# A change to a kernel

A Trainium2 kernel in Tile for eight cores. Each change is traced through the code before it is run; then its result is given, and at the end why.

## The kernel

This version passes the check below.

~~~python
import ml_dtypes
import numpy as np
import concourse.bass as bass
from concourse import mybir
ALLC = ("core_a", "core_b", "hbm")
F32 = mybir.dt.float32
BF = mybir.dt.bfloat16
F16 = mybir.dt.float16
AL = mybir.AluOpType
AF = mybir.ActivationFunctionType
AX = mybir.AxisListType
def input_shard_spec():
    return {
        "L0_attn_dt_bias": (ALLC,),
        "L0_attn_A_log": (ALLC,),
        "L0_attn_D": (ALLC,),
        "L0_attn_norm_weight": (ALLC,),
        "L0_attn_out_proj_w": (None, ALLC),
    }
def _consts():
    P = 128
    i = np.arange(P)
    ident = np.eye(P, dtype=np.float32)
    tri = (i[:, None] <= i[None, :]).astype(np.float32)
    low = (i[:, None] > i[None, :]).astype(np.float32)
    tau = (i % 32) // 4
    hh = i % 4
    live = tau < 4
    m01 = -((tau % 2 == 1) & live).astype(np.float32)
    m2 = 0 * m01
    mA = (tau < 2).astype(np.float32)
    mB = ((tau >= 2) & live).astype(np.float32)
    dA = np.stack([mA * (hh == h) for h in range(4)], 1)
    dB = np.stack([mB * (hh == h) for h in range(4)], 1)
    emask = (i[:, None] // 16 == np.arange(8)[None, :]).astype(np.float32)
    cols = np.concatenate([m01[:, None], m2[:, None], mA[:, None], mB[:, None], dA, dB], 1)
    sel = np.zeros((P, 4, 64), np.float32)
    for p in range(P):
        for c in range(4):
            sel[p, c, 16 * c + p % 16] = 1.0
    f = np.concatenate([tri, low, np.ones((P, P)), cols, np.full((P, 2), -0.5), np.full((P, 2), 0.5), emask, np.full((P, 4), -0.5)], 1).astype(np.float32)
    b = np.concatenate([ident, sel.reshape(P, 256), (i[:, None] % 64 == np.arange(64)[None, :]).astype(np.float32)], 1).astype(ml_dtypes.bfloat16)
    return f, b
def kernel(tc, ins, outs):
    nc = tc.nc
    GR = [list(range(8))]
    hid = ins["L0_attn_hidden_states"]
    win = ins["L0_attn_in_proj_w"]
    cw = ins["L0_attn_conv_w"]
    cbias = ins["L0_attn_conv_b"]
    wout = ins["L0_attn_out_proj_w"]
    out = outs[0]
    xf = hid.rearrange("b t d -> (b t) d")
    outf = out.rearrange("b (c R a) o -> b c R a o", c=4, R=8)
    from contextlib import ExitStack
    with ExitStack() as st:
        cst = st.enter_context(tc.sbuf_pool(name="cst", bufs=1))
        mid = st.enter_context(tc.sbuf_pool(name="mid", bufs=1))
        ps = st.enter_context(tc.psum_pool(name="ps", bufs=1))
        def mm(dtype=F32, n=512):
            return ps.tile([128, n], dtype, name="mm", tag="mm", bufs=2)
        flip = [0]
        def ep(dtype=F32, n=512):
            flip[0] = (flip[0] + 1) % 3
            return (mm, cp, cp)[flip[0]](dtype, n)
        def cp(dtype=F32, n=512):
            return ps.tile([128, n], dtype, name="cp", tag="cp", bufs=4)
        st.enter_context(tc.manual_schedule(engines={mybir.EngineType.Pool, mybir.EngineType.SP}))
        early = tc.sbuf_pool(name="early", bufs=1)
        wk = early.__enter__()
        cf, cb = _consts()
        cbt = cst.tile([128, cb.shape[1]], BF, name="cbt")
        xa = wk.tile([128, 8, 512], BF, name="xa")
        for c in range(4):
            (nc.sync if c % 2 == 0 else nc.scalar).dma_start(xa[:, 2 * c:2 * c + 2], xf[c * 256:(c + 1) * 256, :].rearrange("(c p) d -> p c d", p=128))
        nc.sync.dma_start(cbt[:], nc.inline_tensor(cb, name="cb_tab")[:])
        cft = cst.tile([128, cf.shape[1]], F32, name="cft")
        nc.gpsimd.dma_start(cft[:], nc.inline_tensor(cf, name="cf_tab")[:])
        dtb = cst.tile([128, 16], BF, name="dtb")
        nc.gpsimd.dma_start(dtb[:], ins["L0_attn_dt_bias"][:].unsqueeze(0).to_broadcast([128, 16]))
        alb = cst.tile([128, 16], BF, name="alb")
        nc.gpsimd.dma_start(alb[:], ins["L0_attn_A_log"][:].unsqueeze(0).to_broadcast([128, 16]))
        pid = nc.partition_id()
        prow = wk.tile([16, 512], BF, name="prow")
        prb = wk.tile([32, 128], BF, name="prb")
        wbc = cst.tile([128, 4, 256], BF, name="wbc")
        nc.sync.dma_start_transpose(wbc[:, :, 0:128], win[bass.ds(pid * 128 + 16384, 128), :])
        nc.sync.dma_start_transpose(wbc[:, :, 128:256], win[bass.ds(pid * 128 + 17408, 128), :])
        wdt = cst.tile([128, 4, 16], BF, name="wdt")
        nc.sync.dma_start_transpose(wdt[:], win[bass.ds(pid * 16 + 18432, 16), :])
        nc.gpsimd.dma_start(prow[8:9, :], cw[bass.ds(pid * 128 + 8192, 128)].rearrange("(t p) o k -> t (p o k)", p=128))
        nc.gpsimd.dma_start(prow[9:10, :], cw[bass.ds(pid * 128 + 9216, 128)].rearrange("(t p) o k -> t (p o k)", p=128))
        nc.gpsimd.dma_start(prow[0:8, :], cw[bass.ds(pid * 1024, 1024)].rearrange("(t p) o k -> t (p o k)", p=128))
        nc.gpsimd.dma_start(prb[0:8, :], cbias[bass.ds(pid * 1024, 1024)].rearrange("(t p) -> t p", p=128))
        nc.gpsimd.dma_start(prb[8:9, :], cbias[bass.ds(pid * 128 + 8192, 128)].unsqueeze(0))
        nc.gpsimd.dma_start(prb[9:10, :], cbias[bass.ds(pid * 128 + 9216, 128)].unsqueeze(0))
        nc.scalar.dma_start(prb[10:18, :], ins["L0_attn_norm_weight"][:].rearrange("(t p) -> t p", p=128))
        dsk = cst.tile([128, 16], BF, name="dsk")
        nc.scalar.dma_start(dsk[:], ins["L0_attn_D"][:].unsqueeze(0).to_broadcast([128, 16]))
        whs = cst.tile([128, 4, 1024], BF, name="whs")
        wgt = cst.tile([128, 4, 1024], BF, name="wgt")
        for q in range(2):
            nc.sync.dma_start_transpose(wgt[:, :, 512 * q:512 * q + 512], win[bass.ds(pid * 1024 + 512 * q, 512), :])
        for q in range(2):
            nc.sync.dma_start_transpose(whs[:, :, 512 * q:512 * q + 512], win[bass.ds(pid * 1024 + (8192 + 512 * q), 512), :])
        wo = cst.tile([128, 8, 512], BF, name="wo")
        nc.sync.dma_start_transpose(wo[:], wout[:, :])
        trif, lowf, onesf = (cft[:, k * 128:(k + 1) * 128] for k in range(3))
        col = lambda k: cft[:, 384 + k:385 + k]
        emask = cft[:, 400:408]
        neghalf = cft[:, 408:412]
        identb = cbt[:, 0:128]
        pair = cbt[:, 384:448]
        sel = cbt[:, 128:384].rearrange("p (c m) -> p c m", c=4)
        hst2 = mid.tile([128, 8, 2, 516], BF, name="hst2")
        nc.gpsimd.memset(hst2[:, :, :, 0:3], 0.0)
        hpb = wk.tile([128, 4, 516], BF, name="hpb")
        nc.gpsimd.memset(hpb[:, :, 0:3], 0.0)
        ars = []
        for b in range(2):
            ar = wk.tile([128, 16, 8, 4], F32, name=f"ar{b}")
            nc.gpsimd.memset(ar[:, :, 4:8], 0.0)
            ars.append(ar)
        xT = cst.tile([128, 4, 1024], BF, name="xT")
        def lnstats(srcs, act=False):
            n = len(srcs)
            mv = wk.tile([128, 2, 2], F32, name="mv", bufs=4)
            rs = wk.tile([128, 2], F32, name="rs", bufs=4)
            for j in range(1 if act else n):
                s6 = wk.tile([128, 6], F32, name="s6", bufs=2)
                nc.vector.bn_stats(s6[:], srcs[j])
                nc.vector.bn_aggr(mv[:, j], s6[:])
            if act:
                junk = wk.tile([128, 512], BF, name="junk", bufs=1)
                nc.scalar.activation(junk[:], srcs[1], AF.Copy, scale=1.0 / 512.0, accum_out=mv[:, 1, 0:1])
                nc.scalar.mul(rs[:, 0:1], mv[:, 1, 0:1], -1.0)
                nc.scalar.activation(junk[:], srcs[1], AF.Square, bias=rs[:, 0:1], accum_out=rs[:, 1:2])
                nc.scalar.mul(mv[:, 1, 1:2], rs[:, 1:2], 1.0 / 512.0)
            nc.vector.tensor_single_scalar(rs[:, 0:n], mv[:, 0:n, 1], 1e-5, op=AL.add)
            nc.gpsimd.tensor_tensor(rs[:, 0:n], rs[:, 0:n], neghalf[:, 0:n], AL.pow)
            return mv, rs
        def lnorm(srcs, stats, dsts, evac):
            mv, rs = stats
            res = []
            for j, src in enumerate(srcs):
                xn = wk.tile([128, 512], BF, name="xn", bufs=2)
                nc.vector.tensor_scalar(out=xn[:], in0=src, scalar1=mv[:, j, 0:1], scalar2=rs[:, j:j + 1],
                                        op0=AL.subtract, op1=AL.mult)
                pt = ep(BF, 512)
                for k in range(4):
                    nc.tensor.transpose(pt[:, k * 128:(k + 1) * 128], xn[:, k * 128:(k + 1) * 128], identb)
                evac(dsts[j], pt[:].rearrange("p (k t) -> p k t", k=4))
                res.append(xn)
            return res
        def lnapply(g):
            lnorm([xa[:, c] for c in (2 * g, 2 * g + 1)], lnst[g], [xT[:, :, c * 128:(c + 1) * 128] for c in (2 * g, 2 * g + 1)], nc.scalar.copy)
        lnst = {}
        lnst[0] = lnstats([xa[:, c] for c in (0, 1)])
        lnst[1] = lnstats([xa[:, c] for c in (2, 3)], True)
        lnapply(0)
        lnst[2] = lnstats([xa[:, c] for c in (4, 5)], True)
        lnapply(1)
        lnst[3] = lnstats([xa[:, c] for c in (6, 7)], True)
        pcol = cp()
        for m in range(2):
            for ab in range(2):
                for lo in range(2):
                    k = 2 * m + (lo ^ ab)
                    nc.tensor.matmul(pcol[64 * lo:64 * lo + 64, 20 * m + 10 * ab:20 * m + 10 * ab + 10],
                                     prow[0:10, :].rearrange("t (p k) -> t p k", k=4)[:, 64 * ab:64 * ab + 64, k], identb[0:10, 0:10], start=True, stop=True)
        nc.tensor.matmul(pcol[:, 40:58], prb[0:18, :], identb[0:18, 0:18], start=True, stop=True)
        for k in range(4):
            nc.tensor.matmul(pcol[:, 58 + 2 * k:60 + 2 * k], prow[0:10, :].rearrange("t (p k) -> t p k", k=4)[:, :, k], identb[0:10, 8:10], start=True, stop=True)
        pcf = cst.tile([128, 66], F32, name="pcf")
        nc.vector.tensor_copy(pcf[:], pcol[:, 0:66])
        cbf = lambda t: pcf[:, 40 + t:41 + t]
        nwf = lambda t: pcf[:, 50 + t:51 + t]
        dg = cst.tile([128, 8, 4, 64], BF, name="dg")
        dgb = wk.tile([128, 2, 4, 128], BF, name="dgb")
        def diags(eng, t):
            eng.tensor_tensor(dg[:, t], pair.unsqueeze(1).to_broadcast([128, 4, 64]),
                              pcf[:, 0:40].rearrange("p (k t) -> p t k", k=4)[:, t].unsqueeze(2).to_broadcast([128, 4, 64]), AL.mult)
        for t in range(2):
            for k in range(4):
                nc.vector.tensor_scalar(out=dgb[:, t, k], in0=identb, scalar1=pcf[:, 58 + 2 * k + t:59 + 2 * k + t], scalar2=None, op0=AL.mult)
        dcol = cst.tile([128, 8], F32, name="dcol")
        for s in range(2):
            nc.gpsimd.tensor_copy(dcol[64 * s:64 * s + 64], dsk[64 * s:64 * s + 64].rearrange("p (t s) -> p t s", s=2)[:, :, s])
        lnapply(2)
        lnapply(3)
        for t in range(8):
            diags(nc.gpsimd, t)
        dgd = cst.tile([128, 8, 128], BF, name="dgd")
        nc.gpsimd.tensor_tensor(dgd[:], identb.unsqueeze(1).to_broadcast([128, 8, 128]), dcol[:].unsqueeze(2).to_broadcast([128, 8, 128]), AL.mult)
        fx = cst.tile([128, 512], F32, name="fx")
        wf = xa[:, 0:4]
        nc.sync.dma_start_transpose(wf, ins["L0_ffn_W"][:, :])
        xo = xa[:, 6]
        for b in range(2):
            for c in range(4):
                nc.sync.dma_start(xo[64 * b + 16 * c:64 * b + 16 * c + 16],
                                  xf[bass.ds(pid * 16 + (b * 512 + c * 128), 16), :])
        fb = xa[:, 4]
        nc.sync.dma_start(fb, ins["L0_ffn_b"][:].unsqueeze(0).to_broadcast([128, 512]))
        fat = wk.tile([128, 2, 512], BF, name="fat")
        fA = fat[:, 0].rearrange("p (e k r) -> p e k r", e=8, k=4)
        nc.sync.dma_start(fat[:, 0].rearrange("p (e f) -> p e f", e=8), ins["L0_ffn_A"].rearrange("e (p k) r -> p e (k r)", k=4))
        fA2 = fat[:, 1].rearrange("p (k f) -> p k f", k=4)
        fB = xa[:, 5]
        nc.sync.dma_start(fB, ins["L0_ffn_B"].rearrange("e r o -> (e r) o"))
        fp = wk.tile([128, 8], BF, name="fp")
        nc.sync.dma_start(fp[:], ins["L0_ffn_p_scores"][:].unsqueeze(0).to_broadcast([128, 8]))
        def ffn_compute():
            nc.gpsimd.tensor_copy(fA2.rearrange("p k (e r) -> p e k r", e=8), fA)
            xoT = wk.tile([128, 4, 128], BF, name="xoT")
            xoT4 = wk.tile([128, 4, 128], BF, name="xoT4")
            (xn,) = lnorm([xo], lnstats([xo]), [xoT[:]], nc.vector.tensor_copy)
            pt = mm(BF, 512)
            for k in range(4):
                nc.tensor.transpose(pt[:, k * 128:(k + 1) * 128], xn[:].rearrange("p (q k) -> p k q", k=4)[:, k], identb)
            nc.vector.tensor_copy(xoT4[:], pt[:].rearrange("p (k t) -> p k t", k=4))
            pu = mm()
            for k in range(4):
                nc.tensor.matmul(pu[:, 0:128], fA2[:, k], xoT4[:, k], start=(k == 0), stop=(k == 3))
            fpf = wk.tile([128, 1], F32, name="fpf")
            fps = wk.tile([128, 8], F32, name="fps")
            nc.vector.tensor_tensor_reduce(fps[:], fp[:], emask, 1.0, 0.0, AL.mult, AL.add, fpf[:])
            uT = wk.tile([128, 128], BF, name="uT")
            nc.vector.tensor_scalar(out=uT[:], in0=pu[:, 0:128], scalar1=fpf[:], scalar2=None, op0=AL.mult)
            pz = mm()
            for k in range(4):
                nc.tensor.matmul(pz[:], xoT[:, k], wf[:, k], start=(k == 0), stop=(k == 3))
            z = xa[:, 7]
            nc.vector.tensor_tensor(z, pz[:], fb, AL.add)
            pm = mm()
            nc.tensor.matmul(pm[:], uT[:], fB, start=True, stop=True)
            msb = wk.tile([128, 512], BF, name="msb")
            nc.vector.tensor_copy(msb[:], pm[:])
            nrm = wk.tile([128, 4], F32, name="nrm")
            nc.vector.tensor_tensor_reduce(fx[:], z, z, 1.0, 0.0, AL.mult, AL.add, nrm[:, 0:1])
            nc.vector.tensor_tensor_reduce(fx[:], msb[:], msb[:], 1.0, 0.0, AL.mult, AL.add, nrm[:, 1:2])
            nc.gpsimd.tensor_tensor(nrm[:, 0:2], nrm[:, 0:2], cft[:, 398:400], AL.pow)
            nc.vector.tensor_single_scalar(nrm[:, 1:2], nrm[:, 1:2], 1e-6, op=AL.add)
            nc.vector.reciprocal(nrm[:, 2:3], nrm[:, 1:2])
            nc.vector.tensor_scalar(out=nrm[:, 0:1], in0=nrm[:, 0:1], scalar1=0.5, scalar2=nrm[:, 2:3], op0=AL.mult, op1=AL.mult)
            nc.vector.tensor_single_scalar(nrm[:, 3:4], nrm[:, 0:1], 1.0, op=AL.min)
            nc.vector.scalar_tensor_tensor(out=fx[:], in0=msb[:], scalar=nrm[:, 3:4], in1=z, op0=AL.mult, op1=AL.add)
            return nc.vector.tensor_tensor(fx[:], fx[:], xo, AL.add)
        aexp = cst.tile([128, 16], F32, name="aexp")
        nc.scalar.activation(aexp[:], alb[:], AF.Exp)
        dt = cst.tile([128, 8, 16], F32, name="dt")
        sdo = cst.tile([128, 8, 16], F32, name="sdo")
        dcy = cst.tile([128, 8, 16], F32, name="dcy")
        cdec = cst.tile([128, 8, 16], F32, name="cdec")
        dtw = cst.tile([128, 2, 16], F32, name="dtw")
        Ls = {}
        def decay_ar(b):
            ar = ars[b]
            av4 = av[:, 4 * b:4 * b + 4].rearrange("p c (i h) -> p (c i) h", h=4).unsqueeze(2).to_broadcast([128, 16, 2, 4])
            nc.vector.tensor_copy(ar[:, :, 0:2], av4)
            nc.vector.tensor_scalar(out=ar[:, :, 2:4], in0=av4, scalar1=-1.0, scalar2=None, op0=AL.mult)
            arc = ar[:].rearrange("p (c i) t h -> p c (i t h)", c=4)
            return arc
        def decay_rows(b, arc):
            pv = cp()
            for c in range(4):
                nc.tensor.matmul(pv[:, c * 128:(c + 1) * 128], arc[:, c], trif, start=True, stop=True)
            t0 = wk.tile([128, 512], F16, name="t0")
            nc.vector.tensor_copy(t0[:], pv[:])
            wv = wk.tile([128, 512], F16, name="wv")
            nc.vector.scalar_tensor_tensor(out=wv[:], in0=t0[:], scalar=col(0), in1=pv[:], op0=AL.mult, op1=AL.add)
            rh = cst.tile([128, 4, 4, 128], F16, name=f"rh{b}")
            for h in range(4):
                nc.vector.tensor_scalar(out=rh[:, :, h], in0=wv[:].rearrange("p (c l) -> p c l", c=4),
                                        scalar1=col(4 + h), scalar2=col(8 + h), op0=AL.mult, op1=AL.add)
            lh = cst.tile([128, 4, 128], F16, name=f"lh{b}")
            nc.vector.tensor_scalar(out=lh[:], in0=wv[:].rearrange("p (c l) -> p c l", c=4),
                                    scalar1=col(3), scalar2=col(2), op0=AL.mult, op1=AL.add)
            return lh, rh
        def decay_exps():
            pa = cp()
            avf = av[:].rearrange("p c h -> p (c h)")
            for n, mat in enumerate((trif, lowf, onesf)):
                nc.tensor.matmul(pa[:, 128 * n:128 * n + 128], mat, avf, start=True, stop=True)
            for n, dst in enumerate((sdo, dcy, cdec)):
                nc.scalar.activation(dst[:].rearrange("p c h -> p (c h)"), pa[:, 128 * n:128 * n + 128], AF.Exp)
            for b in range(2):
                nc.vector.tensor_tensor(dtw[:, b], dt[:, 4 * b], dcy[:, 4 * b], AL.mult)
        def decay_matrix(b, c):
            lh, rh = lr[b]
            L = mid.tile([128, 16, 128], BF, name="L", bufs=5)
            Ls[b, c] = L
            ng = L[:].bitcast(F16)
            for i in range(4):
                pg = ps.tile([128, 4, 128], F32, name="Y", tag="Y", bufs=2)
                nc.tensor.matmul(pg[:].rearrange("p h l -> p (h l)"), lh[32 * i:32 * i + 32, c], rh[32 * i:32 * i + 32, c].rearrange("p h l -> p (h l)"),
                                 start=True, stop=True)
                if i % 2 == 0:
                    nc.scalar.activation(ng[:, 4 * i:4 * i + 4], pg[:], AF.Relu, scale=-1.0)
                else:
                    nc.vector.tensor_scalar(out=ng[:, 4 * i:4 * i + 4], in0=pg[:], scalar1=-1.0, scalar2=0.0, op0=AL.mult, op1=AL.max)
            nc.scalar.activation(L[:], ng, AF.Exp, scale=-1.0)
        def inproj(w, wcol, b, pool=mm):
            pp = pool()
            for k in range(4):
                nc.tensor.matmul(pp[:], w[:, k, wcol:wcol + 128], xT[:, k, 512 * b:512 * b + 512], start=(k == 0), stop=(k == 3))
            return pp
        def stack(pp, slot):
            ev = (nc.scalar.copy, nc.vector.tensor_copy)[slot % 2]
            ev(hst2[0:64, slot, 0, 3:515], pp[0:64, :])
            ev(hst2[64:128, slot, 1, 3:515], pp[64:128, :])
            nc.gpsimd.tensor_copy(hst2[64:128, slot, 0, 2:514], hst2[0:64, slot, 0, 3:515])
            nc.gpsimd.tensor_copy(hst2[0:64, slot, 1, 2:514], hst2[64:128, slot, 1, 3:515])
        def conv(slot, t, pool=mm):
            pc = pool()
            for m in range(2):
                for ab in range(2):
                    nc.tensor.matmul(pc[64 * ab:64 * ab + 64, :], dg[:, t, 2 * m + ab], hst2[:, slot, ab, 2 * m:2 * m + 512],
                                     start=(m == 0), stop=(m == 1))
            return pc
        bcgall = [mid.tile([128, 8, 10, 128], BF, name=f"bcgall{b}", tag="big", bufs=2) for b in range(2)]
        def bc_in(b):
            for t in range(2):
                pp = inproj(wbc, 128 * t, b, ep)
                (nc.scalar.copy, nc.vector.tensor_copy)[t](hpb[:, 2 * b + t, 3:515], pp[:])
        def bc_conv(b):
            pcs = []
            for t in range(2):
                pc = ep()
                for k in range(4):
                    nc.tensor.matmul(pc[:], dgb[:, t, k], hpb[:, 2 * b + t, k:k + 512], start=(k == 0), stop=(k == 3))
                pcs.append(pc)
            return pcs
        def bc_gram(b, pcs):
            bt = wk.tile([128, 2, 512], BF, name="bt", bufs=2)
            bcg = wk.tile([128, 10, 128], BF, name="bcg", bufs=2)
            for t in range(2):
                nc.scalar.activation(bt[:, t], pcs[t][:], AF.Silu, bias=cbf(8 + t))
            pt = ep(BF, 512)
            for c in range(3):
                nc.tensor.transpose(pt[:, c * 128:(c + 1) * 128], bt[:, 0, c * 128:(c + 1) * 128], identb)
            nc.vector.tensor_copy(bcg[:, 0:3], pt[:, 0:384].rearrange("p (c n) -> p c n", c=3))
            pg = ep()
            for c in range(4):
                nc.tensor.matmul(pg[:, c * 128:(c + 1) * 128], bt[:, 0, c * 128:(c + 1) * 128], bt[:, 1, c * 128:(c + 1) * 128], start=True, stop=True)
            nc.vector.tensor_tensor(bcg[:, 3:7], pg[:].rearrange("p (c n) -> p c n", c=4), trif.unsqueeze(1).to_broadcast([128, 4, 128]), AL.mult)
            nc.vector.tensor_copy(bcg[:, 7:10], bt[:, 1, 128:512].rearrange("p (c n) -> p c n", c=3))
            return bcg
        hst = cst.tile([128, 8, 1024], BF, name="hst")
        gate = cst.tile([128, 8, 1024], BF, name="gate")
        def hs_in(b, t):
            pp = inproj(whs, 128 * t, b, ep if b == 0 else mm)
            stack(pp, t)
        def hs_conv(b, t):
            pc = conv(t, t, ep if b == 0 else mm)
            nc.scalar.activation(hst[:, t, 512 * b:512 * b + 512], pc[:], AF.Silu, bias=cbf(t))
        def gate_in(b, t):
            pp = inproj(wgt, 128 * t, b, ep if b == 0 else mm)
            nc.scalar.activation(gate[:, t, 512 * b:512 * b + 512], pp[:], AF.Silu)
        lr = {}
        bcgf = lambda g: g.rearrange("p a n -> p (a n)")
        with tc.collective(replica_groups=GR, shared_outs=[g[:] for g in bcgall], sems=2) as cc:
            pdt = cp()
            for c in range(8):
                for k in range(4):
                    nc.tensor.matmul(pdt[:, 16 * c:16 * c + 16], xT[:, k, 128 * c:128 * c + 128], wdt[:, k], start=(k == 0), stop=(k == 3))
            dtx = wk.tile([128, 8, 16], F32, name="dtx")
            nc.vector.tensor_tensor(dtx[:], pdt[:, 0:128].rearrange("p (c h) -> p c h", c=8), dtb[:].unsqueeze(1).to_broadcast([128, 8, 16]), AL.add)
            dab = wk.tile([128, 8, 16], F32, name="dab")
            nc.vector.scalar_tensor_tensor(out=dab[:], in0=dtx[:], scalar=-1.0, in1=dtx[:], op0=AL.mult, op1=AL.max)
            nc.scalar.activation(dab[:], dab[:], AF.Exp, scale=-1.0)
            dln = wk.tile([128, 8, 16], F32, name="dln")
            nc.scalar.activation(dln[:], dab[:], AF.Ln, bias=1.0)
            nc.vector.scalar_tensor_tensor(out=dt[:], in0=dtx[:], scalar=0.0, in1=dln[:], op0=AL.max, op1=AL.add)
            av = wk.tile([128, 8, 16], F32, name="av")
            nc.vector.tensor_tensor(av[:], dt[:], aexp[:].unsqueeze(1).to_broadcast([128, 8, 16]), AL.mult)
            nc.vector.tensor_scalar(out=av[:], in0=av[:], scalar1=-1.0, scalar2=-110.0, op0=AL.mult, op1=AL.max)
            bc_in(0)
            bc_in(1)
            pcs = [bc_conv(0), bc_conv(1)]
            rows = [decay_ar(0), decay_ar(1)]
            bcg = bc_gram(0, pcs[0])
            inc0 = cc.remote_dma_broadcast_einops(bcgall[0][:].rearrange("p g a n -> p g (a n)"), bcgf(bcg[:]),
                                                  remote_sem=cc.sems[0], repeat="R p f -> S p R f")
            lr[0] = decay_rows(0, rows[0])
            bcg = bc_gram(1, pcs[1])
            inc1 = cc.remote_dma_broadcast_einops(bcgall[1][:].rearrange("p g a n -> p g (a n)"), bcgf(bcg[:]),
                                                  remote_sem=cc.sems[1], repeat="R p f -> S p R f")
            lr[1] = decay_rows(1, rows[1])
            cc.wait_inc(cc.sems[0], inc0, acquire=[bcgall[0][:]])
            cc.wait_inc(cc.sems[1], inc1, acquire=[bcgall[1][:]])
        for t in range(4):
            gate_in(0, t)
        for t in range(4):
            hs_in(0, t)
        decay_exps()
        for c in range(2):
            decay_matrix(0, c)
            hs_in(0, 4 + 2 * c)
            hs_in(0, 5 + 2 * c)
        for t in range(4, 8):
            gate_in(0, t)
        for t in range(4):
            hs_conv(0, t)
        last = ffn_compute()
        for t in range(4, 8):
            hs_conv(0, t)
        with tc.issue_after(getattr(last, "ins", last)):
            for t in range(8):
                nc.vector.tensor_scalar(out=wo[:, t], in0=wo[:, t], scalar1=nwf(t), scalar2=None, op0=AL.mult)
        early.__exit__(None, None, None)
        wk2 = st.enter_context(tc.sbuf_pool(name="late", bufs=1, reuse_waits="tile"))
        own = wk2.tile([128, 512], BF, name="own")
        hd = lambda ap: ap.rearrange("p (j g) -> p g j", j=2)
        parts = [wk2.tile([128, 4, 512], BF, name=f"part{b}") for b in range(2)]
        St = {}
        Xd = {}
        Po = {}
        Xw = {}
        Sd = {}
        Yo = {}
        Xg = {}
        def lp(b, dtype=F32, n=512):
            return cp(dtype, n) if b == 0 else ep(dtype, n)
        def prep(b, c):
            G = bcgall[b]
            bc = 4 * b + c
            tok = slice(128 * bc, 128 * bc + 128)
            M = Ls[b, c]
            px = lp(b, BF, 1024)
            for t in range(8):
                nc.tensor.transpose(px[:, 128 * t:128 * t + 128], hst[:, t, tok], identb)
            xd = wk2.tile([128, 16, 64], BF, name="xd", bufs=2)
            Xd[b, c] = xd
            if c < 3:
                xw = wk2.tile([128, 16, 64], BF, name="xw")
                Xw[b, c] = xw
            nc.vector.tensor_tensor(xd[:], px[:].rearrange("p (h e) -> p h e", e=64),
                                    dt[:, bc].unsqueeze(2).to_broadcast([128, 16, 64]), AL.mult)
            if c == 0:
                nc.vector.tensor_tensor(xw[:], px[:].rearrange("p (h e) -> p h e", e=64),
                                        dtw[:, b].unsqueeze(2).to_broadcast([128, 16, 64]), AL.mult)
            elif c < 3:
                nc.gpsimd.tensor_tensor(xw[:], xd[:], dcy[:, bc].unsqueeze(2).to_broadcast([128, 16, 64]), AL.mult)
            nc.vector.tensor_tensor(M[:].rearrange("p (j g) l -> p j g l", j=2), M[:].rearrange("p (j g) l -> p j g l", j=2),
                                    G[:, :, 3 + c].unsqueeze(1).to_broadcast([128, 2, 8, 128]), AL.mult)
            if c < 3:
                if c > 0:
                    sd = wk2.tile([128, 8, 2, 64], BF, name="sd")
                    nc.gpsimd.tensor_tensor(sd[:], St[b, c][:].rearrange("p g (j e) -> p g j e", j=2),
                                            hd(cdec[:, bc]).unsqueeze(3).to_broadcast([128, 8, 2, 64]), AL.mult)
                    Sd[b, c] = sd
        def states(b, c):
            if c == 3:
                return
            G = bcgall[b]
            xw = Xw[b, c]
            Sn = wk2.tile([128, 8, 128], BF, name="S", bufs=2)
            for q in range(2):
                pst = lp(b)
                for g in range(4):
                    nc.tensor.matmul(pst[:, 128 * g:128 * g + 128], G[:, 4 * q + g, c],
                                     xw[:].rearrange("p (j g) e -> p g j e", j=2)[:, 4 * q + g], start=True, stop=True)
                dstS = Sn[:, 4 * q:4 * q + 4].rearrange("p g e -> p (g e)")
                if c > 0:
                    nc.vector.tensor_tensor(dstS, pst[:], Sd[b, c][:, 4 * q:4 * q + 4].rearrange("p g j e -> p (g j e)"), AL.add)
                else:
                    nc.scalar.copy(dstS, pst[:])
            St[b, c + 1] = Sn
        def yoff(b, c):
            if c == 0:
                return
            G = bcgall[b]
            bc = 4 * b + c
            S = St[b, c]
            yo = wk2.tile([128, 1024], BF, name="yo")
            Yo[b, c] = yo
            for q in range(2):
                py = lp(b)
                for g in range(4):
                    nc.tensor.matmul(py[:, 128 * g:128 * g + 128], G[:, 4 * q + g, 6 + c], S[:, 4 * q + g], start=True, stop=True)
                if b == 0 or q == 0:
                    nc.vector.tensor_tensor(
                        yo[:].rearrange("p (j g e) -> p g j e", j=2, g=8)[:, 4 * q:4 * q + 4],
                        py[:].rearrange("p (g j e) -> p g j e", g=4, j=2),
                        hd(sdo[:, bc])[:, 4 * q:4 * q + 4].unsqueeze(3).to_broadcast([128, 4, 2, 64]), AL.mult)
                else:
                    for g in range(4):
                        for j in range(2):
                            h = 8 * j + 4 * q + g
                            nc.scalar.mul(yo[:, 64 * h:64 * h + 64], py[:, 128 * g + 64 * j:128 * g + 64 * j + 64], sdo[:, bc, h:h + 1])
        def ystage(b, c):
            bc = 4 * b + c
            tok = slice(128 * bc, 128 * bc + 128)
            M, xd, yo = Ls[b, c], Xd[b, c], Yo.get((b, c))
            Ys = [ps.tile([128, 4, 128], F32, name="Y", tag="Y", bufs=2) for _ in range(2)]
            for i in range(8):
                nc.tensor.matmul(Ys[i // 4][:, i % 4], dgd[:, i], hst[:, i, tok], start=(i % 4 == 0), stop=False)
            for i in range(8):
                for s in range(2):
                    h = 2 * i + s
                    nc.tensor.matmul(Ys[i // 4][64 * s:64 * s + 64, i % 4], xd[:, h], M[:, h], start=False, stop=(c == 0 and i % 4 == 3))
            if c > 0:
                for i in range(8):
                    nc.tensor.matmul(Ys[i // 4][:, i % 4], yo[:, 128 * i:128 * i + 128], identb, start=False, stop=(i % 4 == 3))
            xg = wk2.tile([128, 8, 128], BF, name="xg", bufs=2)
            Xg[b, c] = xg
            for q in range(2):
                nc.vector.tensor_tensor(xg[:, 4 * q:4 * q + 4], Ys[q][:], gate[:, 4 * q:4 * q + 4, tok], AL.mult)
        def outp(b, c):
            xg = Xg[b, c]
            pgm = lp(b)
            for i in range(8):
                nc.tensor.matmul(pgm[:, 0:128], xg[:, i], xg[:, i], start=(i == 0), stop=(i == 7))
            po = lp(b)
            for i in range(8):
                nc.tensor.matmul(po[:], xg[:, i], wo[:, i], start=(i == 0), stop=(i == 7))
            Po[b, c] = pgm, po
        def evac(b, c):
            pgm, po = Po[b, c]
            gscr = wk2.tile([128, 128], F32, name="gscr")
            rr = wk2.tile([128, 2], F32, name="rr", bufs=2)
            nc.vector.tensor_tensor_reduce(gscr[:], pgm[:, 0:128], identb, 1.0, 0.0, AL.mult, AL.add, rr[:, 0:1])
            nc.vector.tensor_scalar(out=rr[:, 1:2], in0=rr[:, 0:1], scalar1=1.0 / 1024.0, scalar2=1e-5, op0=AL.mult, op1=AL.add)
            nc.gpsimd.tensor_tensor(rr[:, 1:2], rr[:, 1:2], col(12), AL.pow)
            nc.scalar.mul(parts[b][:, c], po[:], rr[:, 1:2])
        def scatter(cc, b, lo, hi, sem):
            recvp = recvps[b]
            inc = cc.remote_dma_broadcast_einops(recvp[:, lo:hi].rearrange("p c o -> p (c o)"), parts[b][:, lo:hi].rearrange("p c o -> p (c o)"),
                                                 remote_sem=sem, rearrange="R (S a) f -> S (R a) f")
            cc.wait_inc(sem, inc, acquire=[recvp[:, lo:hi]])
        def reduce(b, lo, hi):
            pr = cp()
            rows = slice(64 * b + 16 * lo, 64 * b + 16 * hi)
            for c in range(lo, hi):
                nc.tensor.matmul(pr[rows, :], sel[:, c, 16 * lo:16 * hi], recvps[b][:, c], start=(c == lo), stop=(c == hi - 1))
            nc.vector.tensor_tensor(own[rows], pr[rows], fx[rows], AL.add)
        def gather(cc, b, lo, hi, sem):
            rows = slice(64 * b + 16 * lo, 64 * b + 16 * hi)
            ev = every[rows]
            inc = cc.remote_dma_broadcast_einops(ev, own[rows], remote_sem=sem, repeat="R p f -> S p R f")
            cc.wait_inc(sem, inc, acquire=[ev])
        def store(b, c):
            (nc.sync if c % 2 == 0 or b == 0 else nc.scalar).dma_start(
                outf[b, c].rearrange("R a o -> a R o"), every[64 * b + 16 * c:64 * b + 16 * c + 16])
        recvps = [wk2.tile([128, 4, 512], BF, name=f"recvp{b}") for b in range(2)]
        def fill_a(c):
            if c == 0:
                for t in range(4):
                    hs_in(1, t)
                for t in range(4):
                    hs_conv(1, t)
            elif c == 1:
                decay_matrix(1, 0)
                decay_matrix(1, 1)
            else:
                for t in range(4 * c - 8, 4 * c - 4):
                    gate_in(1, t)
        def fill_b(c):
            if c == 0:
                decay_matrix(0, 2)
                decay_matrix(0, 3)
            elif c == 1:
                for t in range(4, 8):
                    hs_in(1, t)
                for t in range(4, 8):
                    hs_conv(1, t)
            elif c == 3:
                decay_matrix(1, 2)
                decay_matrix(1, 3)
        prep(0, 0)
        states(0, 0)
        for c in range(4):
            yoff(0, c)
            if c > 0:
                evac(0, c - 1)
            if c < 3:
                prep(0, c + 1)
            ystage(0, c)
            if c < 3:
                states(0, c + 1)
            fill_a(c)
            outp(0, c)
            fill_b(c)
        prep(1, 0)
        states(1, 0)
        ev = mid.tile([128, 8, 1280], BF, name="every", tag="big", bufs=2)
        every = ev[:, :, 0:512]
        with tc.collective(replica_groups=GR, shared_outs=[recvps[0][:], recvps[1][:], every], sems=6) as cc:
            evac(0, 3)
            scatter(cc, 0, 0, 4, cc.sems[0])
            for c in range(4):
                yoff(1, c)
                if c > 0:
                    evac(1, c - 1)
                if c < 3:
                    prep(1, c + 1)
                if c == 1:
                    reduce(0, 0, 4)
                if c == 2:
                    gather(cc, 0, 0, 4, cc.sems[1])
                    scatter(cc, 1, 0, 2, cc.sems[2])
                ystage(1, c)
                if c < 3:
                    states(1, c + 1)
                outp(1, c)
            evac(1, 3)
            reduce(1, 0, 2)
            gather(cc, 1, 0, 2, cc.sems[3])
            scatter(cc, 1, 2, 4, cc.sems[4])
            reduce(1, 2, 4)
            gather(cc, 1, 2, 4, cc.sems[5])
        for b in range(2):
            for c in range(4):
                store(b, c)
~~~

## The check

Each version is built for the chip and then run in the instruction-level simulator with its race detector on. The run must end, and the outputs must be finite and agree with the reference within bounds. A version can fail by a data race, a semaphore race, a deadlock, NaN or inf, wrong values, a read of memory that it has not written, or a refusal by the build. The simulator fills memory that was never written with NaN and refuses most reads of bytes that still belong to an earlier tile. Tile gives a tile its slot at its first write; tiles of one tag take their slots in the order in which the code first writes them, while other ready work may be reordered; a deadlock over slots is found when the kernel is built.

## Change 1, to the kernel above

~~~diff
--- before.py
+++ after.py
@@ -57,6 +57,7 @@
         cst = st.enter_context(tc.sbuf_pool(name="cst", bufs=1))
         mid = st.enter_context(tc.sbuf_pool(name="mid", bufs=1))
         ps = st.enter_context(tc.psum_pool(name="ps", bufs=1))
+        kp = tc.keep_in_program_order
         def mm(dtype=F32, n=512):
             return ps.tile([128, n], dtype, name="mm", tag="mm", bufs=2)
         flip = [0]
@@ -71,32 +72,34 @@
         cf, cb = _consts()
         cbt = cst.tile([128, cb.shape[1]], BF, name="cbt")
         xa = wk.tile([128, 8, 512], BF, name="xa")
-        for c in range(4):
-            (nc.sync if c % 2 == 0 else nc.scalar).dma_start(xa[:, 2 * c:2 * c + 2], xf[c * 256:(c + 1) * 256, :].rearrange("(c p) d -> p c d", p=128))
-        nc.sync.dma_start(cbt[:], nc.inline_tensor(cb, name="cb_tab")[:])
+        xload = lambda eng, c: eng.dma_start(xa[:, 2 * c:2 * c + 2], xf[c * 256:(c + 1) * 256, :].rearrange("(c p) d -> p c d", p=128))
+        xload(nc.sync, 0)
+        xload(nc.scalar, 1)
+        nc.scalar.dma_start(cbt[:], nc.inline_tensor(cb, name="cb_tab")[:])
+        xload(nc.gpsimd, 2)
+        xload(nc.gpsimd, 3)
         cft = cst.tile([128, cf.shape[1]], F32, name="cft")
+        dtb = cst.tile([128, 16], BF, name="dtb")
+        alb = cst.tile([128, 16], BF, name="alb")
+        dsk = cst.tile([128, 16], BF, name="dsk")
         nc.gpsimd.dma_start(cft[:], nc.inline_tensor(cf, name="cf_tab")[:])
-        dtb = cst.tile([128, 16], BF, name="dtb")
         nc.gpsimd.dma_start(dtb[:], ins["L0_attn_dt_bias"][:].unsqueeze(0).to_broadcast([128, 16]))
-        alb = cst.tile([128, 16], BF, name="alb")
         nc.gpsimd.dma_start(alb[:], ins["L0_attn_A_log"][:].unsqueeze(0).to_broadcast([128, 16]))
-        pid = nc.partition_id()
         prow = wk.tile([16, 512], BF, name="prow")
         prb = wk.tile([32, 128], BF, name="prb")
+        nc.scalar.dma_start(prb[10:18, :], ins["L0_attn_norm_weight"][:].rearrange("(t p) -> t p", p=128))
+        pid = nc.partition_id()
         wbc = cst.tile([128, 4, 256], BF, name="wbc")
         nc.sync.dma_start_transpose(wbc[:, :, 0:128], win[bass.ds(pid * 128 + 16384, 128), :])
         nc.sync.dma_start_transpose(wbc[:, :, 128:256], win[bass.ds(pid * 128 + 17408, 128), :])
         wdt = cst.tile([128, 4, 16], BF, name="wdt")
         nc.sync.dma_start_transpose(wdt[:], win[bass.ds(pid * 16 + 18432, 16), :])
-        nc.gpsimd.dma_start(prow[8:9, :], cw[bass.ds(pid * 128 + 8192, 128)].rearrange("(t p) o k -> t (p o k)", p=128))
-        nc.gpsimd.dma_start(prow[9:10, :], cw[bass.ds(pid * 128 + 9216, 128)].rearrange("(t p) o k -> t (p o k)", p=128))
-        nc.gpsimd.dma_start(prow[0:8, :], cw[bass.ds(pid * 1024, 1024)].rearrange("(t p) o k -> t (p o k)", p=128))
-        nc.gpsimd.dma_start(prb[0:8, :], cbias[bass.ds(pid * 1024, 1024)].rearrange("(t p) -> t p", p=128))
-        nc.gpsimd.dma_start(prb[8:9, :], cbias[bass.ds(pid * 128 + 8192, 128)].unsqueeze(0))
-        nc.gpsimd.dma_start(prb[9:10, :], cbias[bass.ds(pid * 128 + 9216, 128)].unsqueeze(0))
-        nc.scalar.dma_start(prb[10:18, :], ins["L0_attn_norm_weight"][:].rearrange("(t p) -> t p", p=128))
-        dsk = cst.tile([128, 16], BF, name="dsk")
-        nc.scalar.dma_start(dsk[:], ins["L0_attn_D"][:].unsqueeze(0).to_broadcast([128, 16]))
+        nc.scalar.dma_start(prow[8:9, :], cw[bass.ds(pid * 128 + 8192, 128)].rearrange("(t p) o k -> t (p o k)", p=128))
+        nc.scalar.dma_start(prow[9:10, :], cw[bass.ds(pid * 128 + 9216, 128)].rearrange("(t p) o k -> t (p o k)", p=128))
+        nc.scalar.dma_start(prow[0:8, :], cw[bass.ds(pid * 1024, 1024)].rearrange("(t p) o k -> t (p o k)", p=128))
+        nc.scalar.dma_start(prb[0:8, :], cbias[bass.ds(pid * 1024, 1024)].rearrange("(t p) -> t p", p=128))
+        nc.scalar.dma_start(prb[8:9, :], cbias[bass.ds(pid * 128 + 8192, 128)].unsqueeze(0))
+        nc.scalar.dma_start(prb[9:10, :], cbias[bass.ds(pid * 128 + 9216, 128)].unsqueeze(0))
         whs = cst.tile([128, 4, 1024], BF, name="whs")
         wgt = cst.tile([128, 4, 1024], BF, name="wgt")
         for q in range(2):
@@ -108,7 +111,6 @@
         trif, lowf, onesf = (cft[:, k * 128:(k + 1) * 128] for k in range(3))
         col = lambda k: cft[:, 384 + k:385 + k]
         emask = cft[:, 400:408]
-        neghalf = cft[:, 408:412]
         identb = cbt[:, 0:128]
         pair = cbt[:, 384:448]
         sel = cbt[:, 128:384].rearrange("p (c m) -> p c m", c=4)
@@ -122,45 +124,51 @@
             nc.gpsimd.memset(ar[:, :, 4:8], 0.0)
             ars.append(ar)
         xT = cst.tile([128, 4, 1024], BF, name="xT")
-        def lnstats(srcs, act=False):
-            n = len(srcs)
-            mv = wk.tile([128, 2, 2], F32, name="mv", bufs=4)
+        def bn(mv, j, src):
+            s6 = wk.tile([128, 6], F32, name="s6", bufs=2)
+            kp(nc.vector.bn_stats(s6[:], src))
+            kp(nc.vector.bn_aggr(mv[:, j], s6[:]))
+        def actstats(mv, j, src):
+            junk = wk.tile([128, 512], BF, name="junk")
+            na = wk.tile([128, 2], F32, name="na")
+            kp(nc.scalar.activation(junk[:], src, AF.Copy, scale=1.0 / 512.0, accum_out=mv[:, j, 0:1]))
+            kp(nc.scalar.mul(na[:, 0:1], mv[:, j, 0:1], -1.0))
+            kp(nc.scalar.activation(junk[:], src, AF.Square, bias=na[:, 0:1], accum_out=na[:, 1:2]))
+            kp(nc.scalar.mul(mv[:, j, 1:2], na[:, 1:2], 1.0 / 512.0))
+        def lnmv():
+            return wk.tile([128, 2, 2], F32, name="mv", bufs=4)
+        def rstd(mv, n=2):
             rs = wk.tile([128, 2], F32, name="rs", bufs=4)
-            for j in range(1 if act else n):
-                s6 = wk.tile([128, 6], F32, name="s6", bufs=2)
-                nc.vector.bn_stats(s6[:], srcs[j])
-                nc.vector.bn_aggr(mv[:, j], s6[:])
-            if act:
-                junk = wk.tile([128, 512], BF, name="junk", bufs=1)
-                nc.scalar.activation(junk[:], srcs[1], AF.Copy, scale=1.0 / 512.0, accum_out=mv[:, 1, 0:1])
-                nc.scalar.mul(rs[:, 0:1], mv[:, 1, 0:1], -1.0)
-                nc.scalar.activation(junk[:], srcs[1], AF.Square, bias=rs[:, 0:1], accum_out=rs[:, 1:2])
-                nc.scalar.mul(mv[:, 1, 1:2], rs[:, 1:2], 1.0 / 512.0)
-            nc.vector.tensor_single_scalar(rs[:, 0:n], mv[:, 0:n, 1], 1e-5, op=AL.add)
-            nc.gpsimd.tensor_tensor(rs[:, 0:n], rs[:, 0:n], neghalf[:, 0:n], AL.pow)
-            return mv, rs
+            nc.gpsimd.tensor_scalar(out=rs[:, 0:n], in0=mv[:, 0:n, 1], scalar1=1e-5, scalar2=-0.5, op0=AL.add, op1=AL.pow)
+            return rs
         def lnorm(srcs, stats, dsts, evac):
             mv, rs = stats
             res = []
             for j, src in enumerate(srcs):
                 xn = wk.tile([128, 512], BF, name="xn", bufs=2)
-                nc.vector.tensor_scalar(out=xn[:], in0=src, scalar1=mv[:, j, 0:1], scalar2=rs[:, j:j + 1],
-                                        op0=AL.subtract, op1=AL.mult)
+                kp(nc.vector.tensor_scalar(out=xn[:], in0=src, scalar1=mv[:, j, 0:1], scalar2=rs[:, j:j + 1],
+                                           op0=AL.subtract, op1=AL.mult))
                 pt = ep(BF, 512)
                 for k in range(4):
                     nc.tensor.transpose(pt[:, k * 128:(k + 1) * 128], xn[:, k * 128:(k + 1) * 128], identb)
-                evac(dsts[j], pt[:].rearrange("p (k t) -> p k t", k=4))
+                kp(evac(dsts[j], pt[:].rearrange("p (k t) -> p k t", k=4)))
                 res.append(xn)
             return res
         def lnapply(g):
-            lnorm([xa[:, c] for c in (2 * g, 2 * g + 1)], lnst[g], [xT[:, :, c * 128:(c + 1) * 128] for c in (2 * g, 2 * g + 1)], nc.scalar.copy)
-        lnst = {}
-        lnst[0] = lnstats([xa[:, c] for c in (0, 1)])
-        lnst[1] = lnstats([xa[:, c] for c in (2, 3)], True)
+            lnorm([xa[:, c] for c in (2 * g, 2 * g + 1)], (mvs[g], rss[g]), [xT[:, :, c * 128:(c + 1) * 128] for c in (2 * g, 2 * g + 1)], nc.scalar.copy)
+        mvs = [lnmv() for g in range(4)]
+        rss = {}
+        bn(mvs[0], 0, xa[:, 0])
+        bn(mvs[0], 1, xa[:, 1])
+        rss[0] = rstd(mvs[0])
+        bn(mvs[1], 0, xa[:, 2])
+        bn(mvs[1], 1, xa[:, 3])
+        rss[1] = rstd(mvs[1])
+        actstats(mvs[2], 1, xa[:, 5])
         lnapply(0)
-        lnst[2] = lnstats([xa[:, c] for c in (4, 5)], True)
+        bn(mvs[2], 0, xa[:, 4])
+        rss[2] = rstd(mvs[2])
         lnapply(1)
-        lnst[3] = lnstats([xa[:, c] for c in (6, 7)], True)
         pcol = cp()
         for m in range(2):
             for ab in range(2):
@@ -172,7 +180,7 @@
         for k in range(4):
             nc.tensor.matmul(pcol[:, 58 + 2 * k:60 + 2 * k], prow[0:10, :].rearrange("t (p k) -> t p k", k=4)[:, :, k], identb[0:10, 8:10], start=True, stop=True)
         pcf = cst.tile([128, 66], F32, name="pcf")
-        nc.vector.tensor_copy(pcf[:], pcol[:, 0:66])
+        kp(nc.vector.tensor_copy(pcf[:], pcol[:, 0:66]))
         cbf = lambda t: pcf[:, 40 + t:41 + t]
         nwf = lambda t: pcf[:, 50 + t:51 + t]
         dg = cst.tile([128, 8, 4, 64], BF, name="dg")
@@ -181,13 +189,17 @@
             eng.tensor_tensor(dg[:, t], pair.unsqueeze(1).to_broadcast([128, 4, 64]),
                               pcf[:, 0:40].rearrange("p (k t) -> p t k", k=4)[:, t].unsqueeze(2).to_broadcast([128, 4, 64]), AL.mult)
         for t in range(2):
-            for k in range(4):
-                nc.vector.tensor_scalar(out=dgb[:, t, k], in0=identb, scalar1=pcf[:, 58 + 2 * k + t:59 + 2 * k + t], scalar2=None, op0=AL.mult)
+            nc.gpsimd.tensor_tensor(dgb[:, t], identb.unsqueeze(1).to_broadcast([128, 4, 128]),
+                                    pcf[:, 58:66].rearrange("p (k t) -> p t k", k=4)[:, t].unsqueeze(2).to_broadcast([128, 4, 128]), AL.mult)
+        bn(mvs[3], 0, xa[:, 6])
+        bn(mvs[3], 1, xa[:, 7])
+        lnapply(2)
+        rss[3] = rstd(mvs[3])
+        lnapply(3)
+        nc.gpsimd.dma_start(dsk[:], ins["L0_attn_D"][:].unsqueeze(0).to_broadcast([128, 16]))
         dcol = cst.tile([128, 8], F32, name="dcol")
         for s in range(2):
             nc.gpsimd.tensor_copy(dcol[64 * s:64 * s + 64], dsk[64 * s:64 * s + 64].rearrange("p (t s) -> p t s", s=2)[:, :, s])
-        lnapply(2)
-        lnapply(3)
         for t in range(8):
             diags(nc.gpsimd, t)
         dgd = cst.tile([128, 8, 128], BF, name="dgd")
@@ -214,7 +226,17 @@
             nc.gpsimd.tensor_copy(fA2.rearrange("p k (e r) -> p e k r", e=8), fA)
             xoT = wk.tile([128, 4, 128], BF, name="xoT")
             xoT4 = wk.tile([128, 4, 128], BF, name="xoT4")
-            (xn,) = lnorm([xo], lnstats([xo]), [xoT[:]], nc.vector.tensor_copy)
+            mvo = lnmv()
+            s6 = wk.tile([128, 6], F32, name="s6", bufs=2)
+            nc.vector.bn_stats(s6[:], xo)
+            nc.vector.bn_aggr(mvo[:, 0], s6[:])
+            rso = rstd(mvo, 1)
+            xn = wk.tile([128, 512], BF, name="xn", bufs=2)
+            nc.vector.tensor_scalar(out=xn[:], in0=xo, scalar1=mvo[:, 0, 0:1], scalar2=rso[:, 0:1], op0=AL.subtract, op1=AL.mult)
+            pt = mm(BF, 512)
+            for k in range(4):
+                nc.tensor.transpose(pt[:, k * 128:(k + 1) * 128], xn[:, k * 128:(k + 1) * 128], identb)
+            nc.vector.tensor_copy(xoT[:], pt[:].rearrange("p (k t) -> p k t", k=4))
             pt = mm(BF, 512)
             for k in range(4):
                 nc.tensor.transpose(pt[:, k * 128:(k + 1) * 128], xn[:].rearrange("p (q k) -> p k q", k=4)[:, k], identb)
@@ -407,7 +429,7 @@
             hs_conv(0, t)
         with tc.issue_after(getattr(last, "ins", last)):
             for t in range(8):
-                nc.vector.tensor_scalar(out=wo[:, t], in0=wo[:, t], scalar1=nwf(t), scalar2=None, op0=AL.mult)
+                nc.vector.tensor_scalar(out=wo[:, t], in0=wo[:, t], scalar1=nwf(t), scalar2=32.0, op0=AL.mult, op1=AL.mult)
         early.__exit__(None, None, None)
         wk2 = st.enter_context(tc.sbuf_pool(name="late", bufs=1, reuse_waits="tile"))
         own = wk2.tile([128, 512], BF, name="own")
@@ -521,8 +543,7 @@
             gscr = wk2.tile([128, 128], F32, name="gscr")
             rr = wk2.tile([128, 2], F32, name="rr", bufs=2)
             nc.vector.tensor_tensor_reduce(gscr[:], pgm[:, 0:128], identb, 1.0, 0.0, AL.mult, AL.add, rr[:, 0:1])
-            nc.vector.tensor_scalar(out=rr[:, 1:2], in0=rr[:, 0:1], scalar1=1.0 / 1024.0, scalar2=1e-5, op0=AL.mult, op1=AL.add)
-            nc.gpsimd.tensor_tensor(rr[:, 1:2], rr[:, 1:2], col(12), AL.pow)
+            nc.gpsimd.tensor_scalar(out=rr[:, 1:2], in0=rr[:, 0:1], scalar1=1024e-5, scalar2=-0.5, op0=AL.add, op1=AL.pow)
             nc.scalar.mul(parts[b][:, c], po[:], rr[:, 1:2])
         def scatter(cc, b, lo, hi, sem):
             recvp = recvps[b]
~~~

### Trace

1. Hunks in order.
- `kp = tc.keep_in_program_order` is a new name.
- Loads: `xa` chunk 0 goes on SP, chunk 1 on ACT, chunks 2 and 3 on Pool. `cbt`, `prow` and `prb` go on ACT. `dsk` goes on Pool, later than before. `pid` is formed a few lines later.
- `neghalf` is removed.
- `lnstats` becomes `bn`, `actstats`, `lnmv` and `rstd`, with a new tile `na`. Tags `mv`, `rs`, `s6`, `junk` and `xn` stay.
- The `pcf` copy is wrapped in `kp`. `dgb` is built by two Pool instructions.
- `lnapply(2)` and `lnapply(3)` now precede `dcol`.
- The ffn normalisation is inlined, with `mm` in place of `ep`.
- `wo` gains a factor of 32. `evac` loses one Vector instruction.

2. Loads. `xload` with c=2 writes `xa[:, 4:6]` and c=3 writes `xa[:, 6:8]`, so together the four calls cover 0..7 as the loop did. `prow` rows 8, 9 and 0..7 and `prb` rows 0..7, 8, 9 and 10..17 are all still written before `prow[0:10, :]` and `prb[0:18, :]` are read.

Is a cast hidden in the move from Pool to ACT? The Trainium skill's DMA page says only SWDGE casts. `cw` and `cbias` go to BF tiles. The passing code already loads `xf`, the norm weight and `L0_attn_D` into BF on SP or ACT, so those inputs are two bytes wide. The dtype of `cw` and `cbias` is not printed; one dtype for all inputs is likely, and a small risk stays here.

ACT now addresses through `pid`, where before SP and Pool did. The printed call `nc.partition_id()` names no engine, so nothing printed limits it to those two.

3. `dsk` is declared early and first written by `nc.gpsimd.dma_start(dsk[:], ...)`, just above the two `dcol` copies. Tile makes the copies wait for the DMA. Its only reader is `dcol`, so no earlier read exists.

4. Statistics coverage. `mvs[0]` gets j=0,1 from `bn`, and so do `mvs[1]` and `mvs[3]`. `mvs[2]` gets j=1 from `actstats(mvs[2], 1, xa[:, 5])` and j=0 from `bn(mvs[2], 0, xa[:, 4])`. Each `rstd` call follows both halves: `rss[2]` comes after the `bn` of chunk 4, and `rss[3]` after chunks 6 and 7. No half is left as NaN.

In `actstats`, `na[:, 0:1]` is minus the mean and feeds the Square as its bias. `na[:, 1:2]` takes the sum of squared deviations, and the 1/512 multiply yields the variance in column 1. `bn_aggr` writes the same (mean, variance) pair. The arithmetic matches.

5. `rstd` on Pool: `in0=mv[:, 0:n, 1]` is [128,2] in SBUF, fp32, with a stride of two elements; the output is `rs[:, 0:n]`. (var + 1e-5)^-0.5 equals the old add followed by pow with a -0.5 tensor. Pool touches no PSUM here. Pool pow was in use before as a tensor-tensor operation; the Trainium skill does not say whether the immediate form is refused. For n=1 only column 0 is read, which `bn_aggr` writes in the ffn.

6. Slots. `mv` has 4 buffers. First writes go `mvs[0]`, `mvs[1]`, `mvs[2]` (ACT), `mvs[3]`, then `mvo`, which takes the slot of `mvs[0]` after `lnapply(0)`. `rs` follows the same pattern: four, then `rso`. `na` and `junk` are used by one call each. `xn` has 2 buffers: trip 3 waits for the transposes of trip 1, which need only a PSUM slot. The ffn `xn` is the ninth and comes later still.

7. Can the kept orders make a cycle? Vector order: bn 0,1,2,3; the two `xn` of group 0; bn 4; the `xn` of group 1; the `pcf` copy; bn 6,7; the `xn` of groups 2 and 3. ACT order: four `actstats` instructions, then eight evacuations. Pool order: loads, memsets, `rss[0]`, `rss[1]`, `rss[2]`, two `dgb`, `rss[3]`, the `dsk` load, `dcol`, `diags`.
- `rss[1]` needs bn 2,3, which precede every `xn`.
- `rss[2]` needs bn 4, behind the group 0 `xn`, which needs `rss[0]`, earlier on Pool.
- `dgb` needs `pcf`, behind the group 1 `xn`, which needs `rss[1]`, earlier on Pool. `pcol` needs ACT loads that wait on no Pool work.
- `rss[3]` needs bn 7, behind the `pcf` copy, which does not need `dgb`.
- The ACT evacuations stand behind `actstats`, which needs only the Pool load at the head.

Every edge points backward.

8. PSUM tags. `flip` gives group 0: cp, cp; group 1: mm, cp; `pcol`: cp; group 2: cp, mm; group 3: cp, cp. The fifth cp tile waits for group 0's first evacuation, an earlier ACT instruction.

The ffn now takes mm instead of one `ep`, so later `ep` picks shift by one. The ffn's `pt`, `pt`, `pu`, `pz`, `pm` each have a reader on Vector before the second next one, and mm has 2 slots.

For b=1, `outp` holds `pgm` and `po` across `yoff`'s two `py`: four consecutive picks contain at most two mm and at most three cp, within 2 and 4. At `prep(1,0)` and `states(1,0)` the two cp held from `outp(0,3)` plus at most two more make 4, and px and pst are released by their own readers. `reduce` takes a cp after `evac` of the previous c. No shift gives a slot cycle. Banks stay 2+4+2=8.

9. `dgb`: old scalar column 58+2k+t. New: `pcf[:, 58:66]` as `p (k t) -> p t k`, taken at t, gives element k at 58+2k+t. The operands are identb [128,4,128] and [128,4,128]; all lie in SBUF. The values are identical.

10. `evac`: with ss the Gram diagonal sum, old r = (ss/1024 + 1e-5)^-0.5. New r' = (ss + 1024e-5)^-0.5 = r/32. `wo` is multiplied by nwf and then 32.0, a power of two, so bf16 rounding is unchanged. `wo` is read only in `outp`, and its `po` only by the `nc.scalar.mul` in `evac`. `gscr` and `pgm` use no `wo`. Did any other reader use the unscaled r? `rr` has none.

11. Removed names: `neghalf` appeared only in `lnstats`, and `lnstats` only in the replaced lines; `lnorm` still receives (mv, rs). The ffn's `xn` remains bound for `xoT4`. `xo` is `xa[:, 6]`, reloaded after `lnapply(3)`, and the tracked accesses order that load.

12. Space, since the sum is near 212,992 bytes. cst is 91,320; mid is 16,512+20,480+40,960=77,952. early, with 32-byte padding and `na`, is 41,984. Total 211,256, leaving about 1.7 KiB. The growth is 32 bytes, so it fits.

13. Weighing. No fault was followed to a failure. What remains open is the builder's handling of `kp` and of the Pool immediate pow, and the unseen dtypes of `cw` and `cbias`. The riskiest new access is the Pool read of `pcf` in `dgb`, with Pool in program order; it closes because `kp(nc.vector.tensor_copy(pcf[:], pcol[:, 0:66]))` depends on no later Pool work. The forecast is a pass.

Verdict before the run: it passes the check (chance of passing: 83 in 100).

### Result

The version was refused by the build.

~~~text
AssertionError: tensor_scalar on nc.gpsimd: op0=add and op1=pow must each be one of bypass, add, subtract, mult, max, min, is_equal, is_gt, is_ge, is_le, is_lt, the Pool engine's TENSOR_SCALAR op set (neuron-cc: NCC_IXCG966 "Instruction engine check failed (Pool)"; a bit-vector op pair is a Vector-engine-only form there, NCC_IBIR766). not_equal and the bit-vector ops run on nc.vector.tensor_scalar; divide, pow, mod and abs_max on neither engine's tensor_scalar
~~~

## Trying a fix

The message refuses `tensor_scalar` on `nc.gpsimd` with op0=add and op1=pow: add belongs to the Pool set for that instruction, pow does not, and pow is on neither engine's `tensor_scalar`. Change 1 wrote the pair in `rstd`, first called for `rss[0]`, and again in `evac` with 1024e-5 and -0.5. The passing kernel took the power with a Pool `tensor_tensor` whose second operand is a table of -0.5, so that form builds. Each place needs an allowed add followed by that power. Both stay on Pool, which keeps the Vector instructions removed as the change intended; moving pow to Vector's `tensor_scalar` would be refused too. `rstd` needs `neghalf` back, columns 408 to 411 of `cft`; `evac` uses `col(12)`, column 396, also -0.5. No other `nc.gpsimd.tensor_scalar` is printed.

~~~diff
--- before.py
+++ after.py
@@ -112,4 +112,5 @@
         col = lambda k: cft[:, 384 + k:385 + k]
         emask = cft[:, 400:408]
+        neghalf = cft[:, 408:412]
         identb = cbt[:, 0:128]
         pair = cbt[:, 384:448]
@@ -140,5 +141,6 @@
         def rstd(mv, n=2):
             rs = wk.tile([128, 2], F32, name="rs", bufs=4)
-            nc.gpsimd.tensor_scalar(out=rs[:, 0:n], in0=mv[:, 0:n, 1], scalar1=1e-5, scalar2=-0.5, op0=AL.add, op1=AL.pow)
+            nc.gpsimd.tensor_scalar(out=rs[:, 0:n], in0=mv[:, 0:n, 1], scalar1=1e-5, scalar2=None, op0=AL.add)
+            nc.gpsimd.tensor_tensor(rs[:, 0:n], rs[:, 0:n], neghalf[:, 0:n], AL.pow)
             return rs
         def lnorm(srcs, stats, dsts, evac):
@@ -544,5 +546,6 @@
             rr = wk2.tile([128, 2], F32, name="rr", bufs=2)
             nc.vector.tensor_tensor_reduce(gscr[:], pgm[:, 0:128], identb, 1.0, 0.0, AL.mult, AL.add, rr[:, 0:1])
-            nc.gpsimd.tensor_scalar(out=rr[:, 1:2], in0=rr[:, 0:1], scalar1=1024e-5, scalar2=-0.5, op0=AL.add, op1=AL.pow)
+            nc.gpsimd.tensor_scalar(out=rr[:, 1:2], in0=rr[:, 0:1], scalar1=1024e-5, scalar2=None, op0=AL.add)
+            nc.gpsimd.tensor_tensor(rr[:, 1:2], rr[:, 1:2], col(12), AL.pow)
             nc.scalar.mul(parts[b][:, c], po[:], rr[:, 1:2])
         def scatter(cc, b, lo, hi, sem):
~~~

Only add remains in Pool's `tensor_scalar`, and the powers use the form that passed before. The values stay (var + 1e-5)^-0.5 and (ss + 1024e-5)^-0.5. No tile is added. The power in `rss[0]` now waits for the `cft` load, which is issued earlier on Pool and waits for no compute, so no cycle forms. The first refusal may hide another: the later `kp` calls, the kept orders and the space total were not yet judged by the builder. Chance of passing: 84 in 100.

The patched version passed the check.

The run confirms that the build accepts add alone on Pool followed by the tensor power, and that the outputs agree; the patched version was not run on a chip. The patch cures the fault. It gives up only the single-instruction form: one more Pool instruction in each `rstd` and `evac`. The Vector adds stay removed and the factor 32.0 stays. No other place needs mending. The mends of `rstd` and `evac` were not tested apart.

## Why change 1 failed

The rule that decides is an engine's op set for one instruction: a power allowed in a Pool `tensor_tensor` is not thereby allowed in `tensor_scalar`. The rule comes from the build's own check. Before the change these lines were protected by their split: Vector did the add, and Pool only raised to a tensor exponent.

On a chip. The build refuses this version, so no program exists and nothing reaches a chip.

The trace in hindsight. Step 5 reached the right line and let it go. It wrote that Pool pow "was in use before as a tensor-tensor operation", left the immediate form open, and step 13 listed it among what remains open and still forecast a pass. The printed passing code gave a warning: all three of its Pool powers are `nc.gpsimd.tensor_tensor(..., AL.pow)` against constant columns, the one on `nrm` with `cft[:, 398:400]` as the exponent tensor. No `tensor_scalar` there carries pow.

Step 10 checked the arithmetic of `evac` (r/32 against 32.0), which the patched version keeps, but never asked whether its instruction was legal, though it has the same op pair.

Step 13 names the `dgb` read of `pcf` as the riskiest access, and step 2 spends its doubt on the dtypes of `cw` and `cbias`. The message concerns neither, and the patched version passes with both left as they were.

Step 12 pads `early` but not cst. With `cft` padded from 1,648 to 1,664 bytes and `pcf` from 264 to 288, cst is 91,360 and the total 211,296; the conclusion that it fits stands.

To carry over. When a change moves an op into another instruction or to another engine, check it against the op set of that instruction on that engine. Here a Pool `tensor_tensor` power was folded into a `tensor_scalar` with an immediate exponent: by the message, pow is in neither engine's `tensor_scalar`, though the passing kernel runs it as a Pool `tensor_tensor`.
